# A change to a kernel

A Trainium2 kernel in raw Bass for eight cores. Each change is traced through the code before it is run; then its result is given, and at the end why.

## The inputs

From the reference program:

~~~python
kernel_name = 'mk_sandwich_d1_jaxref_2048_308333'
def setup_inputs(seed: int = 0):
    np.random.seed(seed)
    _w = jnp.asarray
    def _L0_attn_setup():
        import jax, jax.numpy as jnp
        import numpy as np
        B, S, DM = (2, 2048, 2048)
        H, KVH, HD = (16, 4, 128)
        REP = H // KVH
        ROPE_BASE = 10000.0
        EPS = 1e-06
        def _rope_tables(seq_len, dim):
            inv_freq = 1.0 / ROPE_BASE ** (jnp.arange(0, dim, 2, dtype=jnp.float32) / dim)
            t = jnp.arange(seq_len, dtype=jnp.float32)
            freqs = jnp.outer(t, inv_freq)
            emb = jnp.concatenate([freqs, freqs], -1)
            return (jnp.cos(emb), jnp.sin(emb))
        def _rotate_half(x):
            d = x.shape[-1] // 2
            return jnp.concatenate([-x[..., d:], x[..., :d]], axis=-1)
        key = jax.random.key(seed)
        k0, k1, k2, k3, k4 = jax.random.split(key, 5)
        w = lambda k, o, i: jax.random.normal(k, (o, i), jnp.float32) * (1.0 / np.sqrt(i))
        return {'x': jax.random.normal(k0, (B, S, DM), jnp.float32), 'Wq': w(k1, H * HD, DM), 'Wk': w(k2, KVH * HD, DM), 'Wv': w(k3, KVH * HD, DM), 'Wo': w(k4, DM, H * HD)}
    _L0_attn_in = _L0_attn_setup()
    def _L0_ffn_setup():
        import jax, jax.numpy as jnp
        import numpy as np
        EPS = 1e-08
        def _quantize(w):
            gamma = jnp.mean(jnp.abs(w))
            return jnp.clip(jnp.round(w / (gamma + EPS)), -1.0, 1.0)
        def _bitlinear(x, w):
            return jnp.matmul(x, _quantize(w).T)
        key = jax.random.key(seed)
        k1, k2, k3, k4 = jax.random.split(key, 4)
        d, h = (2048, 5632)
        x = jax.random.normal(k1, (4, 2048, d), dtype=jnp.float32)
        w1 = jax.random.normal(k2, (h, d), dtype=jnp.float32)
        w2 = jax.random.normal(k3, (h, d), dtype=jnp.float32)
        w3 = jax.random.normal(k4, (d, h), dtype=jnp.float32)
        return {'x': x, 'w1': w1, 'w2': w2, 'w3': w3}
    _L0_ffn_in = _L0_ffn_setup()
    _d = {
        "L0_attn_x": _L0_attn_in["x"],
        "L0_attn_Wq": _L0_attn_in["Wq"],
        "L0_attn_Wk": _L0_attn_in["Wk"],
        "L0_attn_Wv": _L0_attn_in["Wv"],
        "L0_attn_Wo": _L0_attn_in["Wo"],
        "L0_ffn_w1": _L0_ffn_in["w1"],
        "L0_ffn_w2": _L0_ffn_in["w2"],
        "L0_ffn_w3": _L0_ffn_in["w3"],
    }
    _x0 = _d["L0_attn_x"]
    _d["L0_attn_x"] = jax.random.normal(jax.random.fold_in(jax.random.key(seed), 1), (8, 2048, 2048), dtype=_x0.dtype)
    del _x0
    return _d
~~~

## The kernel

This version passes the check below. Parts that the changes do not touch are left out, as marked.

~~~python
import numpy as np
import ml_dtypes
from contextlib import ExitStack
import concourse.bass as bass
import concourse.mybir as mybir
from concourse.bass_utils import run_bass_kernel_spmd
from concourse.alu_op_type import AluOpType as OP
F32 = mybir.dt.float32
BF16 = mybir.dt.bfloat16
FP8 = mybir.dt.float8e4
AF = mybir.ActivationFunctionType
AXL = mybir.AxisListType
BF = ml_dtypes.bfloat16
S, D, HD = 2048, 2048, 128
NT = 16
HFF = 5632
NHC = HFF // 128
NW = HFF * D
# ... lines 19 to 24 stand in the diff
KF = 131072
VT = 147456
RING = 163840
WB = 180224
CS = 188416
TMP = 196608
FIX = 208896
W3Q = 65536
HIDO = 155648
QS = 188416
SB = 200704
SIG = 204800
HID0 = 163840
HID1 = 0
X1D = 24576
OD = 40960
class Pieces:
    def __init__(self):
        self.rows = []
        self.at = {}
# ... lines 45 to 51 stand in the diff
            self.at.setdefault(place, []).append(n)
            tot[eng] += 1
            self.cnt.append(dict(tot))
            if kind != "gam":
                self.cast[(kind, idx)] = tot[eng]
        def gamma(place, engs):
            for e in engs:
                k = next(gam, None)
                if k is not None:
                    put(place, e, "gam", k)
        for c in range(8):
            put(("x", 0), "A", "wv", c)
# ... lines 64 to 70 stand in the diff
            if 13 <= r < 17:
                strip = r - 13
            elif 29 <= r < 33:
                strip = 4 + r - 29
            elif 45 <= r < 49:
                strip = 8 + r - 45
            elif 56 <= r < 60:
                strip = 12 + r - 56
            if strip is not None:
                put(("u", r), "A", "wq", 2 * strip)
                put(("u", r), "A", "wq", 2 * strip + 1)
                gamma(("u", r), "D")
            elif r >= 68:
# ... lines 84 to 97 stand in the diff
PC = Pieces()
NPC = len(PC.rows)
NRA, NRD = PC.cnt[-1]["A"], PC.cnt[-1]["D"]
def q_unit(r):
    if r < 16:
        return r % 4, r // 4
# ... lines 104 to 122 stand in the diff
            sl = n % 2 if n < 4 else (n - 2) % 3
            seen[sl] += 1
            self.slot.append(sl)
            self.use.append(seen[sl])
            self.prev.append(last[sl])
            last[sl] = n
# ... lines 129 to 135 stand in the diff
def build_nc():
    nc = bass.Bass("TRN2", target_bir_lowering=False)
    def ext(name, shape, dt=F32):
        return nc.dram_tensor(name, shape, dt, kind="ExternalInput").ap()
    x0 = ext("x0", [S, D])
    wqk = ext("wqk", [20, 2, 128, 1024])
    wv = ext("wv", [8, 128, 1024])
    wo = ext("wo", [16, 2, 128, 1024])
    w1s = ext("w1s", [NHC, 128, 2048])
    w2s = ext("w2s", [NHC, 128, 2048])
    w3s = ext("w3s", [NHC, 128, 2048])
    cosd = ext("cosd", [128, S], BF16)
    sind = ext("sind", [128, S], BF16)
    cst = ext("cst", [128, 512], BF16)
    y = nc.dram_tensor("y", [S, D], F32, kind="ExternalOutput").ap()
    x1s = nc.dram_tensor("x1s", [S, D], F32, kind="Internal").ap()
    hids = nc.dram_tensor("hids", [8, 128, NHC, 256], BF16, kind="Internal").ap()
    with ExitStack() as ctx:
        big = ctx.enter_context(nc.sbuf_tensor("arena", [128, ARENA_F32], F32))
        psa = ctx.enter_context(nc.psum_tensor("psa", [128, 2048], F32))
        psb = ctx.enter_context(nc.psum_tensor("psb", [128, 2048], F32))
        arena = big[:]
        def sem(name):
            return ctx.enter_context(nc.semaphore(name))
        def f32(off, cols):
            return arena[:, off // 4:off // 4 + cols]
# ... lines 162 to 165 left out
        def bank(k, c0=0, n=512):
            t = psa if k < 4 else psb
            return t[:, 512 * (k % 4) + c0:512 * (k % 4) + c0 + n]
        def bank16(k):
            return bank(k).bitcast(BF16)
        def after(eng, s, n):
            if n > 0:
                eng.wait_ge(s, n)
# ... lines 174 to 192 left out
        gcol = f32(FIX + 1024, 220)
        onesf = f32(FIX + 1904, 128)
        stats = [f32(FIX + 2416 + 96 * n, 24) for n in range(2)]
        col = f32(FIX + 2608, 64)
        mv = [col[:, 2 * n:2 * n + 2] for n in range(2)]
        lnv = [col[:, 4 + n:5 + n] for n in range(2)]
        rstd = [col[:, 6 + n:7 + n] for n in range(2)]
        mv2, lnv2, rstd2 = col[:, 8:10], col[:, 10:11], col[:, 11:12]
        nmr = col[:, 12:13]
        eps_ln, eps_ln4, eps_at = col[:, 13:14], col[:, 14:15], col[:, 15:16]
        gsum = col[:, 16:19]
        thr = col[:, 20:26]
        wo_t = b16(XN, 16 * 2048).rearrange("p (c o) -> p c o", o=2048)
        ob = [f32(KF + 8192 * n, 2048) for n in range(2)]
        xr = [f32(VT + 8192 * n, 2048) for n in range(2)]
        cring = [f32(RING + 8192 * n, 2048) for n in range(3)]
# ... lines 209 to 214 stand in the diff
                b16(HID1, NHC * 256).rearrange("p (h t) -> p h t", t=256)]
        x1d = [f32(X1D + 8192 * n, 2048) for n in range(2)]
        od = [f32(OD + 8192 * n, 2048) for n in range(2)]
        def strip(g, h):
            if g == 3:
                return b16([WB, WB + 4096, KF, KF + 4096][h], 2048)
            return b16(49152 + 4096 * h, 2048)
        def unit_strip(r):
            return strip(None if r < 16 else (r - 16) // 16, r % 4)
        def qchunk(g, i):
            return q_all[:, 4 * g:4 * g + 4, 128 * i:128 * i + 128]
        def hv(ap):
            return ap.rearrange("p (h t) -> p h t", t=128)
        x_ld = [sem(f"x_ld{n}") for n in range(4)]
        c_ld = sem("cst_ld")
        cs_ld = sem("cossin_ld")
        r_ld = [sem(f"ring_ld{n}") for n in range(4)]
        r_act, r_dve = sem("ring_act"), sem("ring_dve")
        setup = sem("setup")
        a_bn, a_stat, a_ln, a_rstd = sem("a_bn"), sem("a_stat"), sem("a_ln"), sem("a_rstd")
        a_xn, a_tr, a_xnt = sem("a_xn"), sem("a_tr"), sem("a_xnt")
        a_pv, a_v = sem("a_pv"), sem("a_v")
        a_p, a_qb, a_cs, a_rot = sem("a_p"), sem("a_qb"), sem("a_cs"), sem("a_rot")
        a_exp, a_min, a_fin = sem("a_exp"), sem("a_min"), sem("a_fin")
        t_s, t_m, t_nd, t_ln, t_x = sem("t_s"), sem("t_m"), sem("t_nd"), sem("t_ln"), sem("t_x")
        t_o, t_sc, t_st = sem("t_o"), sem("t_sc"), sem("t_st")
        t_kt, t_ke = sem("t_kt"), sem("t_ke")
        xr_ld = [sem(f"xr_ld{n}") for n in range(2)]
        x1_st = [sem(f"x1_st{n}") for n in range(2)]
        b_u, b_cp, b_bn, b_st1, b_ln1 = sem("b_u"), sem("b_cp"), sem("b_bn"), sem("b_st1"), sem("b_ln1")
        b_r1, b_nm, b_xb, b_x1 = sem("b_r1"), sem("b_nm"), sem("b_xb"), sem("b_x1")
        b_bn2, b_st2, b_ln2, b_r2 = sem("b_bn2"), sem("b_st2"), sem("b_ln2"), sem("b_r2")
# ... lines 247 to 253 stand in the diff
        h_first = sem("hid_first")
        x1_ld = [sem(f"x1_ld{n}") for n in range(2)]
# ... lines 256 to 261 stand in the diff
        ND = [sum(parts(t) for t in range(k)) for k in range(NT + 1)]
        block = ctx.enter_context(nc.Block())
        @block.sync
        def _(sp):
            def load_piece(n):
                _, kind, k = PC.rows[n]
                if kind == "wv":
                    src = wv[k]
                elif kind == "wk":
                    src = wqk[k // 2, k % 2]
                elif kind == "wq":
                    src = wqk[4 + k // 2, k % 2]
                elif kind == "wo":
                    src = wo[k // 2, k % 2]
                else:
                    w = w1s if k < 88 else w2s
                    src = w[(k % 88) // 2, :, 1024 * (k % 2):1024 * (k % 2) + 1024]
                if n >= 4:
                    if PC.rows[n - 4][0] == "A":
                        sp.wait_ge(r_act, PC.cnt[n - 4]["A"])
                    else:
                        sp.wait_ge(r_dve, PC.cnt[n - 4]["D"])
                sp.dma_start(out=ring[n % 4], in_=src).then_inc(r_ld[n % 4], 16)
            def load_pieces(place):
                for n in PC.at.get(place, []):
                    load_piece(n)
            sp.dma_start(out=cst_t, in_=cst).then_inc(c_ld, 16)
            load_pieces(("x", 0))
            for i in range(1, NT):
                if i == 8:
                    sp.dma_start(out=cos_t, in_=cosd).then_inc(cs_ld, 16)
                if i == 9:
                    sp.dma_start(out=sin_t, in_=sind).then_inc(cs_ld, 16)
                load_pieces(("x", i))
            for r in range(NU):
                load_pieces(("u", r))
            for n in range(4):
                load_pieces(("t", n))
# ... lines 300 to 306 stand in the diff
                if p is None:
                    if SC.slot[n] < 2:
                        sp.wait_ge(r_act, NRA)
# ... lines 310 to 315 stand in the diff
                    sp.wait_ge(c_sgn, SC.signs[SC.rows[p]])
                sl = SC.slot[n]
                sp.dma_start(out=cring[sl], in_=src).then_inc(s_ld[sl], 16)
            for i in range(NT):
                load_pieces(("b", i))
            for n in range(len(SC.rows)):
                load_strip(n)
            def load_x1(t):
                if t < 2:
                    sp.wait_ge(c_u, len(UNITS))
                    sp.wait_ge(x1_st[t], 128)
                else:
                    sp.wait_ge(d_y, ND[t - 1])
                sp.dma_start(out=x1d[t % 2], in_=x1s[128 * t:128 * t + 128, :]).then_inc(x1_ld[t % 2], 16)
            sp.wait_ge(h_st[0], 16 * 20)
            sp.wait_ge(h_st[1], 16 * 20)
            sp.wait_ge(c_sgn, 2 * NHC + NHC)
            sp.dma_start(out=hbuf[0][:, 0:40], in_=hids[0, :, 0:40]).then_inc(h_first, 16)
            sp.wait_ge(h_st[0], 16 * 22)
            sp.wait_ge(h_st[1], 16 * 22)
            sp.dma_start(out=hbuf[0][:, 40:44], in_=hids[0, :, 40:44]).then_inc(h_ld[0], 16)
            load_x1(0)
            sp.dma_start(out=hbuf[1], in_=hids[1]).then_inc(h_ld[1], 16)
            load_x1(1)
            for t in range(2, NT):
                if t % 2 == 0 and t + 2 < NT:
                    sp.wait_ge(d_u, 4 * t)
                    sp.dma_start(out=hbuf[(t // 2 + 1) % 2], in_=hids[t // 2 + 1]).then_inc(
                        h_ld[(t // 2 + 1) % 2], 16)
                load_x1(t)
            sp.wait_ge(y_st[0], 16 * 8)
            sp.wait_ge(y_st[1], 16 * (7 + 4))
        @block.gpsimd
        def _(pool):
            for i in range(NT):
                after(pool, a_xn, i - 3)
# ... lines 352 to 355 left out
            for i in range(NT):
                pool.wait_ge(b_x1, i + 1)
                pool.dma_start(out=x1s[128 * i:128 * i + 128, :], in_=ob[i % 2]).then_inc(x1_st[i % 2], 16)
# ... lines 359 to 361 left out
            for hc in range(NHC):
                pool.wait_ge(c_hid, 4 * hc + 4)
                pool.dma_start(out=hids[:, :, hc, :].rearrange("a p t -> p a t"),
                               in_=hout[hc % 2].rearrange("p (a t) -> p a t", t=256)).then_inc(h_st[hc % 2], 16)
            for t in range(NT):
                n = D // parts(t)
# ... lines 368 to 372 left out
        def _(pe):
            def transposes(src, banks, s, first_wait):
                for half in range(2):
                    first_wait(half)
                    for k in range(8):
                        d = 8 * half + k
                        mm = pe.transpose(bank16(banks[half])[:, 128 * k:128 * k + 128],
                                          src[:, 128 * d:128 * d + 128], ident)
                    mm.then_inc(s, 1)
            def t1(i):
# ... lines 383 to 385 left out
                def banks_free(half):
                    after(pe, a_xnt, 2 * (i - 2) + half + 1)
                transposes(xnb[i % 2], (4, 5) if i % 2 == 0 else (6, 7), a_tr, banks_free)
            def v_unit(i):
                pe.wait_ge(a_xnt, 2 * i + 2)
                if i == 0:
                    pe.wait_ge(r_act, PC.cast[("wv", 7)])
                after(pe, a_v, i - 1)
                for d in range(16):
                    mm = pe.matmul(bank(i % 2), xn_all[:, i // 4, d, 128 * (i % 4):128 * (i % 4) + 128],
                                   wvb[:, 512 * d:512 * d + 512], start=(d == 0), stop=(d == 15))
                mm.then_inc(a_pv, 1)
# ... lines 398 to 402 left out
            def unit_mms(r, d0, d1):
                w = unit_strip(r)
                tb = q_unit(r)[1]
                for d in range(d0, d1):
                    mm = pe.matmul(bank(r % 2), w[:, 128 * d:128 * d + 128], xn_all[:, tb, d],
                                   start=(d == 0), stop=(d == 15))
                return mm
            def rot(r):
                pe.wait_ge(a_cs, r + 1)
                after(pe, a_fin, r)
                pe.matmul(bank(2), ident, qc, start=True, stop=False)
                pe.matmul(bank(2), perm, qs, start=False, stop=True).then_inc(a_rot, 1)
            def scores(j):
                g, i = j // 16, j % 16
                pe.wait_ge(a_fin, 16 + 16 * g + 4 * (i // 4) + 4)
                after(pe, t_m, j)
                pe.matmul(bank(3), kf_all[:, g, 128 * i:128 * i + 128], qchunk(g, i),
                          start=True, stop=True).then_inc(t_s, 1)
            def state(j):
# ... lines 422 to 428 left out
                pe.matmul(bank(6, 0, 128), kt, v_all[:, i, 128 * g:128 * g + 128],
                          start=(i == 0), stop=False, skip_group_check=True)
                pe.matmul(bank(6, 128, 128), kt, ones,
                          start=False, stop=False, skip_group_check=True).then_inc(t_sc, 1)
            def num_den(j):
                g, i = j // 16, j % 16
                pe.wait_ge(t_m, j + 1)
                after(pe, t_o, j)
                if i > 0:
                    pe.wait_ge(t_st, upd_count(j - 1))
                pe.matmul(bank(4), v_all[:, i, 128 * g:128 * g + 128], sm[j % 2],
                          start=True, stop=(i == 0))
                if i > 0:
                    pe.matmul(bank(4), st[(j - 1) % 2][:, 0:128], qchunk(g, i), start=False, stop=True)
                after(pe, t_x, j)
                mm = pe.matmul(bank(5), ones, sm[j % 2], start=True, stop=(i == 0))
                if i > 0:
                    mm = pe.matmul(bank(5), st[(j - 1) % 2][:, 128:256], qchunk(g, i),
                                   start=False, stop=True)
                mm.then_inc(t_nd, 1)
            def k_tokens(b):
                after(pe, t_ke, b)
                pe.wait_ge(a_fin, 16)
                for k in range(4):
                    i = 4 * (b % 4) + k
                    mm = pe.transpose(bank16(7)[:, 128 * k:128 * k + 128],
                                      kf_all[:, b // 4, 128 * i:128 * i + 128], ident)
                mm.then_inc(t_kt, 1)
            for r in range(NU):
                sidx, tb = q_unit(r)
                if r < 16:
                    pe.wait_ge(r_act, PC.cast[("wk", 2 * sidx + 1)])
                    pe.wait_ge(a_xnt, 8 * tb + 8)
                elif tb == 0:
                    pe.wait_ge(r_act, PC.cast[("wq", 2 * (sidx - 4) + 1)])
# ... lines 464 to 483 left out
            def wo_mm(i, oc, b, u):
                return pe.matmul(bank(BR[u % 6]), q_all[:, oc, 128 * i:128 * i + 128],
# ... lines 486 to 488 left out
            for n in range(7):
# ... lines 490 to 502 left out
                for oc in range(oc_next, oc_next + (4 if n == 6 else 2)):
                    pe.wait_ge(r_act, PC.cast[("wo", 2 * oc + 1)])
                    for b in ([0, 1, 3] if n == 0 else range(4)):
                        mm = wo_mm(0, oc, b, b)
                        if oc == 15:
                            mm.then_inc(b_u, 1)
                oc_next += 2
            def t2(i, banks):
                pe.wait_ge(b_xn, i + 1)
                def banks_free(half):
                    after(pe, b_xnt, 2 * (i - 1) + half + 1)
                transposes(xn2[i % 2], banks, b_tr, banks_free)
            xn2 = xnb
            for i in range(1, NT):
                if i == 1:
                    pe.wait_ge(t_o, 64)
                    pe.wait_ge(t_m, 64)
                for b in range(4):
                    u = 4 * i + b
                    after(pe, b_cp, u - 5)
                    for oc in range(16):
                        mm = wo_mm(i, oc, b, u)
                    mm.then_inc(b_u, 1)
                if i == 1:
                    pe.wait_ge(t_x, 64)
                    pe.wait_ge(t_st, 60)
# ... lines 529 to 565 stand in the diff
                return pe.matmul(bank(4 * (t % 2) + b), hbuf[(t // 2) % 2][:, hc, 128 * (t % 2):128 * (t % 2) + 128],
                                 w3q[:, hc, 512 * b:512 * b + 512], start=(hc == 0), stop=(hc == NHC - 1))
            for t in range(NT):
                if t == 0:
                    pe.wait_ge(c_sig, 4 * NHC)
                    pe.wait_ge(c_q, 3 * NHC)
                    pe.wait_ge(h_first, 16)
                    for hc in range(NHC):
                        if hc == 40:
                            pe.wait_ge(h_ld[0], 16)
                        for b in range(4):
                            mm = ffn2_mm(0, b, hc)
                            if hc == NHC - 1:
                                mm.then_inc(d_u, 1)
# ... lines 580 to 583 left out
                if t == 1:
                    pe.wait_ge(c_hid, 4 * NHC)
                for b in range(4):
                    after(pe, d_cp, 4 * (t - 2) + b + 1)
                    for hc in range(NHC):
                        mm = ffn2_mm(t, b, hc)
                    mm.then_inc(d_u, 1)
        @block.scalar
        def _(act):
            def use_pieces(place):
                for n in PC.of(place, "A"):
                    _, kind, k = PC.rows[n]
                    act.wait_ge(r_ld[n % 4], 16 * (n // 4 + 1))
                    src = ring[n % 4]
                    if kind == "gam":
                        act.activation(src, src, AF.Abs, accum_out=gcol[:, k:k + 1]).then_inc(r_act, 1)
                        continue
                    if kind == "wv":
                        dst = wvb[:, 1024 * k:1024 * k + 1024]
                    elif kind == "wk":
                        dst = strip(None, k // 2)[:, 1024 * (k % 2):1024 * (k % 2) + 1024]
                    elif kind == "wq":
# ... lines 606 to 608 left out
                        elif h < 2:
# ... lines 610 to 616 left out
                    act.copy(dst, src).then_inc(r_act, 1)
# ... lines 618 to 627 left out
            def copy_v(i):
                act.wait_ge(a_pv, i + 1)
                act.copy(v_all[:, i], bank(i % 2)).then_inc(a_v, 1)
# ... lines 631 to 642 left out
            def copy_qb(r):
                act.wait_ge(a_p, r + 1)
                after(act, a_cs, r - 1)
                act.copy(qb[r % 2], bank(r % 2)).then_inc(a_qb, 1)
            def exp_r(r):
                act.wait_ge(a_rot, r + 1)
                after(act, a_fin, r)
                act.activation(ex, bank(2), AF.Exp).then_inc(a_exp, 1)
            def recip(j):
                act.wait_ge(t_nd, j + 1)
                after(act, t_o, j)
                act.activation(rc, bank(5), AF.Ln, bias=eps_at).then_inc(t_ln, 1)
# ... lines 655 to 664 left out
            def copy_o(i, b):
                u = 4 * i + b
                act.wait_ge(b_u, u + 1)
                if b == 0:
                    if i < 2:
                        act.wait_ge(t_s, 64)
                    else:
                        act.wait_ge(x1_st[i % 2], 16 * (i // 2))
                        act.wait_ge(b_xn, i - 1)
                act.copy(ob[i % 2][:, 512 * b:512 * b + 512], bank(BR[u % 6])).then_inc(b_cp, 1)
# ... lines 675 to 683 left out
            def rstd_x1(i):
                act.wait_ge(b_st2, i + 1)
                act.activation(lnv2, mv2[:, 1:2], AF.Ln, bias=eps_ln4, scale=4.0).then_inc(b_ln2, 1)
                act.wait_ge(b_ln2, i + 1)
                act.activation(rstd2, lnv2, AF.Exp, scale=-0.5).then_inc(b_r2, 1)
            def evict2(i):
                for half in range(2):
                    act.wait_ge(b_tr, 2 * i + half + 1)
                    act.copy(q_all[:, 8 * half:8 * half + 8, 128 * i:128 * i + 128],
                             hv(bank16(((5, 6) if i < 15 else (3, 7))[half]))).then_inc(b_xnt, 1)
            def signs(row):
                kind, k = row
                n = SC.n[row]
                c = SC.signs[row]
# ... lines 698 to 713 stand in the diff
                after(act, c_q, c - 1)
                act.activation(sb, src, AF.Sign, bias=thr[:, 2 * w + 1:2 * w + 2]).then_inc(c_sgn, 1)
            for b in range(4):
                copy_o(0, b)
            use_pieces(("b", 0))
            for i in range(1, NT + 1):
                rstd_o(i - 1)
                if i >= 2:
                    evict2(i - 2)
                x_bias(i - 1)
                if i < NT:
                    copy_o(i, 0)
                    copy_o(i, 1)
                rstd_x1(i - 1)
                if i < NT:
                    copy_o(i, 2)
                    copy_o(i, 3)
                    use_pieces(("b", i))
                if i >= 14:
                    signs(("q", i - 14))
# ... lines 734 to 754 stand in the diff
                if b == 0:
                    after(act, y_st[t % 2], 16 * (t // 2))
                    if t < 2:
                        act.wait_ge(c_u, len(UNITS))
                act.copy(od[t % 2][:, 512 * b:512 * b + 512], bank(4 * (t % 2) + b)).then_inc(d_cp, 1)
            def rstd_d(t):
                act.wait_ge(d_st, t + 1)
                act.activation(lnv[0], mv[0][:, 1:2], AF.Ln, bias=eps_ln4).then_inc(d_ln, 1)
                act.wait_ge(d_ln, t + 1)
                act.activation(rstd[0], lnv[0], AF.Exp, scale=-0.5).then_inc(d_r, 1)
            def bias_d(t):
                act.wait_ge(d_nm, t + 1)
                act.wait_ge(x1_ld[t % 2], 16 * (t // 2 + 1))
                n = D // parts(t)
                for c in range(0, D, n):
# ... lines 770 to 781 left out
        def _(dve):
# ... lines 783 to 785 left out
            dve.memset(gcol, 0.0)
            dve.memset(onesf, 1.0).then_inc(setup, 1)
            def use_pieces(place):
                for n in PC.of(place, "D"):
                    k = PC.rows[n][2]
                    dve.wait_ge(r_ld[n % 4], 16 * (n // 4 + 1))
                    dve.reduce_sum(gcol[:, k:k + 1], ring[n % 4], axis=AXL.X,
                                   apply_absolute_value=True).then_inc(r_dve, 1)
            def bn(src, st_, b, s):
                return dve.bn_stats(st_[:, 6 * b:6 * b + 6], src[:, 512 * b:512 * b + 512]).then_inc(s, 1)
# ... lines 796 to 801 left out
            def norm1(i):
                dve.wait_ge(a_rstd, i + 1)
                after(dve, a_tr, 2 * (i - 1))
                dve.tensor_scalar(xnb[i % 2], xb[i % 4], mv[i % 2][:, 0:1], rstd[i % 2],
                                  OP.subtract, OP.mult).then_inc(a_xn, 1)
# ... lines 807 to 812 left out
            def cos_sin(r):
                tb = q_unit(r)[1]
# ... lines 815 to 817 left out
                after(dve, a_rot, r)
                dve.tensor_tensor(qc, qb[r % 2], cos_t[:, 512 * tb:512 * tb + 512], OP.mult)
                dve.tensor_tensor(qs, qb[r % 2], sin_t[:, 512 * tb:512 * tb + 512], OP.mult).then_inc(a_cs, 1)
            def clip(r):
                dve.wait_ge(a_exp, r + 1)
                dve.tensor_scalar(ex, ex, 1.0, None, OP.min).then_inc(a_min, 1)
            def elu1(r):
                sidx, tb = q_unit(r)
                dst = (kf_all[:, sidx] if sidx < 4 else q_all[:, sidx - 4])[:, 512 * tb:512 * tb + 512]
                dve.wait_ge(a_min, r + 1)
                dve.scalar_tensor_tensor(dst, bank(2), 1.0, ex, OP.add, OP.max).then_inc(a_fin, 1)
            def masked(j):
                dve.wait_ge(t_s, j + 1)
                after(dve, t_nd, j - 1)
                dve.tensor_tensor(hv(sm[j % 2]), hv(bank(3)),
                                  mask[:, None, :].to_broadcast([128, 4, 128]), OP.mult).then_inc(t_m, 1)
            def state_copy(j):
# ... lines 835 to 837 left out
                after(dve, t_nd, j)
                dve.tensor_copy(st[j % 2], bank(6, 0, 256)).then_inc(t_st, 1)
            def attn_out(j):
                dve.wait_ge(t_x, j + 1)
                dve.tensor_tensor(qchunk(j // 16, j % 16), hv(bank(4)), hv(rc), OP.mult).then_inc(t_o, 1)
            def k_tokens(b):
                dve.wait_ge(t_kt, b + 1)
                after(dve, t_sc, upd_count(4 * b - 5) if b >= 2 else 0)
# ... lines 846 to 864 left out
            def stat_o(i, b):
                dve.wait_ge(b_cp, 4 * i + b + 1)
                bn(ob[i % 2], stats[0], b, b_bn)
            def aggr_o(i):
                dve.wait_ge(b_bn, 4 * i + 4)
                dve.bn_aggr(mv[0], stats[0]).then_inc(b_st1, 1)
            def neg_mean(i):
                dve.wait_ge(b_r1, i + 1)
                dve.tensor_scalar(nmr, mv[0][:, 0:1], rstd[0], -1.0, OP.mult, OP.mult).then_inc(b_nm, 1)
            def x1_tile(i):
                dve.wait_ge(b_xb, i + 1)
                dve.scalar_tensor_tensor(ob[i % 2], ob[i % 2], rstd[0], xr[i % 2],
                                         OP.mult, OP.add).then_inc(b_x1, 1)
                dve.wait_ge(b_x1, i + 1)
                for b in range(4):
# ... lines 880 to 885 stand in the diff
                    dve.wait_ge(b_tr, 2 * (i - 1))
                else:
                    dve.wait_ge(a_p, NU)
                dve.tensor_scalar(xnb[i % 2], ob[i % 2], mv2[:, 0:1], rstd2,
                                  OP.subtract, OP.mult).then_inc(b_xn, 1)
            for b in range(3):
                stat_o(0, b)
            use_pieces(("b", 0))
            for i in range(1, NT + 1):
                stat_o(i - 1, 3)
                aggr_o(i - 1)
                neg_mean(i - 1)
                x1_tile(i - 1)
                if i < NT:
                    stat_o(i, 0)
                    stat_o(i, 1)
                norm2(i - 1)
                if i < NT:
# ... lines 904 to 921 stand in the diff
                    dve.tensor_tensor(qst[s % 3], qst[s % 3], sb, OP.add).then_inc(c_q, 1)
            def add_signs(row):
                dve.wait_ge(c_sgn, SC.signs[row])
                dst = qst[row[1] % 3] if row[0] == "q" else w3q[:, row[1]]
# ... lines 926 to 962 stand in the diff
                bn(od[t % 2], stats[0], b, d_bn)
            def finish(t):
                dve.wait_ge(d_bn, 4 * t + 4)
                dve.bn_aggr(mv[0], stats[0]).then_inc(d_st, 1)
                dve.wait_ge(d_r, t + 1)
                dve.tensor_scalar(nmr, mv[0][:, 0:1], rstd[0], -1.0, OP.mult, OP.mult).then_inc(d_nm, 1)
                n = D // parts(t)
                for k in range(parts(t)):
                    dve.wait_ge(d_xb, ND[t] + k + 1)
                    dve.scalar_tensor_tensor(od[t % 2][:, n * k:n * k + n], od[t % 2][:, n * k:n * k + n],
                                             rstd[0], x1d[t % 2][:, n * k:n * k + n],
                                             OP.mult, OP.add).then_inc(d_y, 1)
            for t in range(NT):
                for b in range(4):
# ... lines 977 to 979 left out
def _host_pack(Wq, Wk, Wv, Wo, w1, w2, w3):
# ... lines 981 to 987 left out
    w1p = np.ascontiguousarray(
        f(w1).reshape(NHC, 128, 16, 128).transpose(0, 3, 2, 1)).reshape(NHC, 128, 2048)
    w2p = np.ascontiguousarray(
        f(w2).reshape(NHC, 128, 16, 128).transpose(0, 3, 2, 1)).reshape(NHC, 128, 2048)
    w3p = np.ascontiguousarray(f(w3).reshape(D, NHC, 128).transpose(1, 2, 0))
# ... lines 993 to 1007 left out
def kernel(L0_attn_x, L0_attn_Wq, L0_attn_Wk, L0_attn_Wv, L0_attn_Wo,
# ... lines 1009 to 1014 left out
    shared = dict(wqk=wqk, wv=wvp, wo=wop, w1s=w1p, w2s=w2p, w3s=w3p, cosd=cos, sind=sin, cst=cst)
    in_maps = [dict(x0=np.ascontiguousarray(x[c]), **shared) for c in range(8)]
    res = run_bass_kernel_spmd(nc, in_maps, core_ids=list(range(8)))
    return np.stack([np.asarray(r["y"], np.float32) for r in res.results], 0)
~~~

## The check

Each version is built for the chip and then run in the instruction-level simulator with its race detector on. The run must end, and the outputs must be finite and agree with the reference within bounds. A version can fail by a data race, a semaphore race, a deadlock, NaN or inf, wrong values, a read of memory that it has not written, or a refusal by the build. The simulator fills memory that was never written with NaN and refuses most reads of bytes that still belong to an earlier tile.

## Change 1, to the kernel above

~~~diff
--- before.py
+++ after.py
@@ -19,6 +19,8 @@
 EPS_LN, EPS_ATT, EPS_Q = 1e-5, 1e-6, 1e-8
 NU = 80
 LAG = 22
+NA = 10
+NW2A = 28
 ARENA_F32 = 52984
 Q0 = 0
 XN = 65536
@@ -45,7 +47,7 @@
         self.cnt = []
         self.cast = {}
         tot = {"A": 0, "D": 0}
-        gam = iter(range(176))
+        gam = iter(range(88 + 2 * NW2A))
         def put(place, eng, kind, idx):
             n = len(self.rows)
             self.rows.append((eng, kind, idx))
@@ -64,7 +66,7 @@
         for i in range(1, NT):
             if 4 <= i < 12:
                 put(("x", i), "A", "wk", i - 4)
-            if i >= 6:
+            if i >= 8:
                 gamma(("x", i), "A")
         for r in range(NU):
             strip = None
@@ -84,14 +86,14 @@
                 put(("u", r), "A", "wo", 2 * (r - 68))
                 put(("u", r), "A", "wo", 2 * (r - 68) + 1)
             elif r >= LAG and r % 2:
-                gamma(("u", r), "ADA")
+                gamma(("u", r), "A")
             else:
                 gamma(("u", r), "AD")
         for n in range(4):
             put(("t", n), "A", "wo", 24 + 2 * n)
             put(("t", n), "A", "wo", 25 + 2 * n)
         for i in range(NT):
-            gamma(("b", i), "ADA")
+            gamma(("b", i), "ADA" if i % 2 == 0 else "AD")
         assert next(gam, None) is None
     def of(self, place, eng):
         return [n for n in self.at.get(place, []) if self.rows[n][0] == eng]
@@ -104,19 +106,35 @@
     return 4 + 4 * ((r - 16) // 16) + r % 4, (r // 4) % 4
 def upd_count(j):
     return 15 * (j // 16) + min(j % 16 + 1, 15)
-UNITS = [(0, 0), (0, 1), (0, 2), (1, 0), (1, 1), (1, 2), (0, 3), (1, 3)]
-for _s in range(2, 2 * NHC):
+SEQ = ([2 * h for h in range(NA)] + [2 * h + 1 for h in range(NA)] + list(range(2 * NA, 2 * NHC)))
+POS = {s: p for p, s in enumerate(SEQ)}
+UNITS = [(0, 0), (0, 1), (0, 2), (2, 0), (2, 1), (2, 2), (0, 3), (2, 3)]
+for _s in SEQ[2:]:
     UNITS += [(_s, _t) for _t in range(4)]
 UIDX = {u: n for n, u in enumerate(UNITS)}
-G3_AT = {h: [k for k in range(3 * h, 3 * h + 3) if k < NHC] for h in range(15)}
-Q3_AT = {16 + h: [2 * h, 2 * h + 1] for h in range(22)}
+GATES = [(s // 2, t) for s, t in UNITS if s % 2 == 0]
+GIDX = {g: n for n, g in enumerate(GATES)}
+def unit_bank(s, tb):
+    return 4 * ((s // 2 if s // 2 < NA else s) % 2) + tb
+PREV_USER = {}
+_last = {}
+for _u in UNITS:
+    PREV_USER[_u] = _last.get(unit_bank(*_u))
+    _last[unit_bank(*_u)] = _u
+NG2 = NHC - NW2A
+G2_AT = {p: [NW2A + 2 * p, NW2A + 2 * p + 1] for p in range(NG2 // 2)}
+G3_AT = {p: [k for k in range(3 * (p - 10) // 2, 3 * (p - 9) // 2) if k < NHC] for p in range(10, 40)}
+P_G2, P_G3 = 8, 40
+Q3_AT = {p: [p - 42] for p in range(42, 42 + NHC)}
 class Strips:
     def __init__(self):
         self.rows = [("q", 0), ("q", 1), ("q", 2), ("q", 3)]
-        for h in range(NHC):
-            self.rows += [("g", k) for k in G3_AT.get(h, [])]
-            self.rows += [("w", k) for k in Q3_AT.get(h, [])]
-            self.rows += [("q", 2 * h + 4 + k) for k in range(2) if h + 2 < NHC]
+        for p in range(2 * NHC):
+            self.rows += [("h", k) for k in G2_AT.get(p, [])]
+            self.rows += [("g", k) for k in G3_AT.get(p, [])]
+            self.rows += [("w", k) for k in Q3_AT.get(p + 1, [])]
+            if p + 4 < 2 * NHC:
+                self.rows.append(("q", p + 4))
         self.slot, self.use, self.prev = [], [], []
         seen, last = [0, 0, 0], [None, None, None]
         for n in range(len(self.rows)):
@@ -129,7 +147,7 @@
         self.n = {row: n for n, row in enumerate(self.rows)}
         self.signs, c = {}, 0
         for row in self.rows:
-            if row[0] != "g":
+            if row[0] in "qw":
                 c += 1
                 self.signs[row] = c
 SC = Strips()
@@ -209,6 +227,7 @@
         qst = [b16(QS + 4096 * n, 2048) for n in range(3)]
         sb = b16(SB, 2048)
         sig = [f32(SIG + 2048 * n, 512) for n in range(2)]
+        gate = [f32(W3Q + 8192 * n, 2048) for n in range(NA)]
         hout = [b16(HIDO + 4096 * n, 2048) for n in range(2)]
         w3q = f8(W3Q, NHC * 2048).rearrange("p (h o) -> p h o", o=2048)
         hbuf = [b16(HID0, NHC * 256).rearrange("p (h t) -> p h t", t=256),
@@ -247,7 +266,7 @@
         b_xn, b_tr, b_xnt = sem("b_xn"), sem("b_tr"), sem("b_xnt")
         g_sum, g_mm, g_thr = sem("g_sum"), sem("g_mm"), sem("g_thr")
         s_ld = [sem(f"strip_ld{n}") for n in range(3)]
-        c_sgn, c_q, c_g3 = sem("c_sgn"), sem("c_q"), sem("c_g3")
+        c_sgn, c_q, c_g2, c_g3 = sem("c_sgn"), sem("c_q"), sem("c_g2"), sem("c_g3")
         c_u, c_sig, c_hid = sem("c_u"), sem("c_sig"), sem("c_hid")
         h_st = [sem(f"hid_st{n}") for n in range(2)]
         h_ld = [sem(f"hid_ld{n}") for n in range(2)]
@@ -256,6 +275,10 @@
         d_u, d_cp, d_bn, d_st, d_ln = sem("d_u"), sem("d_cp"), sem("d_bn"), sem("d_st"), sem("d_ln")
         d_r, d_nm, d_xb, d_y = sem("d_r"), sem("d_nm"), sem("d_xb"), sem("d_y")
         y_st = [sem(f"y_st{n}") for n in range(2)]
+        def gate_tile(hc, tb):
+            if hc < NA:
+                return gate[hc][:, 512 * tb:512 * tb + 512]
+            return sig[(4 * hc + tb) % 2]
         BR = [0, 1, 2, 7, 3, 4]
         def parts(t):
             return 4 if t == NT - 1 else 1
@@ -300,7 +323,9 @@
             def load_strip(n):
                 kind, k = SC.rows[n]
                 if kind == "q":
-                    src = (w1s if k % 2 == 0 else w2s)[k // 2]
+                    src = (w1s if SEQ[k] % 2 == 0 else w2s)[SEQ[k] // 2]
+                elif kind == "h":
+                    src = w2s[k]
                 else:
                     src = w3s[k]
                 p = SC.prev[n]
@@ -310,6 +335,8 @@
                         sp.wait_ge(r_dve, NRD)
                     else:
                         sp.wait_ge(b_tr, 32)
+                elif SC.rows[p][0] == "h":
+                    sp.wait_ge(c_g2, SC.rows[p][1] - NW2A + 1)
                 elif SC.rows[p][0] == "g":
                     sp.wait_ge(c_g3, SC.rows[p][1] + 1)
                 else:
@@ -529,37 +556,43 @@
                 if i == 13:
                     pe.wait_ge(b_xnt, 24)
                     pe.wait_ge(g_sum, 1)
-                    pe.matmul(bank(5, 0, 2), onesf, gsum[:, 0:2], start=True, stop=True).then_inc(g_mm, 1)
+                    pe.matmul(bank(5, 0, 1), onesf, gsum[:, 0:1], start=True, stop=True).then_inc(g_mm, 1)
                     pe.wait_ge(g_thr, 1)
                 t2(i - 1, (5, 6))
             for s, tb in UNITS:
-                hc, k = s // 2, s % 2
-                if (s, tb) == (1, 1):
+                p = POS[s]
+                if (s, tb) == (2, 1):
                     t2(15, (3, 7))
                 if (s, tb) == (0, 0):
                     pe.wait_ge(b_xnt, 24)
-                if (s, tb) == (1, 1):
+                if (s, tb) == (2, 1):
                     pe.wait_ge(b_xnt, 30)
                 if (s, tb) == (0, 3):
                     pe.wait_ge(b_xnt, 32)
-                if s == 0:
-                    if tb < 3:
-                        pe.wait_ge(b_cp, 61 + tb)
+                if s == 0 and tb < 3:
+                    pe.wait_ge(b_cp, 61 + tb)
                 if tb == 0:
-                    pe.wait_ge(c_q, SC.signs[("q", s)])
-                if hc >= 1:
-                    if k == 0:
-                        pe.wait_ge(c_sig, 4 * (hc - 1) + tb + 1)
+                    pe.wait_ge(c_q, SC.signs[("q", p)])
+                prev = PREV_USER[(s, tb)]
+                if prev is not None:
+                    if prev[0] % 2 == 0:
+                        pe.wait_ge(c_sig, GIDX[(prev[0] // 2, tb)] + 1)
                     else:
-                        pe.wait_ge(c_hid, 4 * (hc - 1) + tb + 1)
-                if hc == 15 and k == 0 and tb == 2:
-                    pe.wait_ge(c_hid, 4 * (hc - 1) + 1)
+                        pe.wait_ge(c_hid, 4 * (prev[0] // 2) + tb + 1)
+                if p == P_G2 and tb == 2:
+                    pe.wait_ge(c_sig, GIDX[(p - 1, 0)] + 1)
                     pe.wait_ge(g_sum, 2)
+                    pe.matmul(bank(4, 0, 1), onesf, gsum[:, 1:2], start=True, stop=True).then_inc(g_mm, 1)
+                if p == P_G2 + 1 and tb == 0:
+                    pe.wait_ge(g_thr, 2)
+                if p == P_G3 and tb == 2:
+                    pe.wait_ge(c_hid, 4 * (p // 2 - 1) + 1)
+                    pe.wait_ge(g_sum, 3)
                     pe.matmul(bank(4, 0, 1), onesf, gsum[:, 2:3], start=True, stop=True).then_inc(g_mm, 1)
-                if hc == 15 and k == 1 and tb == 0:
-                    pe.wait_ge(g_thr, 2)
+                if p == P_G3 + 1 and tb == 0:
+                    pe.wait_ge(g_thr, 3)
                 for d in range(16):
-                    mm = pe.matmul(bank(4 * k + tb), qst[s % 3][:, 128 * d:128 * d + 128],
+                    mm = pe.matmul(bank(unit_bank(s, tb)), qst[p % 3][:, 128 * d:128 * d + 128],
                                    q_all[:, d, 512 * tb:512 * tb + 512], start=(d == 0), stop=(d == 15))
                 mm.then_inc(c_u, 1)
             def ffn2_mm(t, b, hc):
@@ -698,16 +731,19 @@
                 act.wait_ge(s_ld[SC.slot[n]], 16 * SC.use[n])
                 src = cring[SC.slot[n]]
                 if kind == "q":
-                    w = k % 2
+                    w = SEQ[k] % 2
                     if k == 0:
                         act.wait_ge(g_thr, 1)
+                    if k == NA:
+                        act.wait_ge(g_thr, 2)
                     if k >= 3:
-                        act.wait_ge(c_u, max(UIDX[(k - 3, t)] for t in range(4)) + 1)
+                        act.wait_ge(c_u, max(UIDX[(SEQ[k - 3], t)] for t in range(4)) + 1)
                     dst = qst[k % 3]
                 else:
                     w = 2
                     if k == 0:
-                        act.wait_ge(g_thr, 2)
+                        act.wait_ge(g_thr, 3)
+                        act.wait_ge(c_hid, 4 * NA)
                     dst = w3q[:, k]
                 act.activation(dst, src, AF.Sign, bias=thr[:, 2 * w:2 * w + 1],
                                saturate=False if kind == "w" else None)
@@ -734,21 +770,30 @@
             def sigmoid(hc, tb):
                 n = 4 * hc + tb
                 act.wait_ge(c_u, UIDX[(2 * hc, tb)] + 1)
-                after(act, c_hid, n - 1)
-                act.activation(sig[n % 2], bank(tb), AF.Sigmoid).then_inc(c_sig, 1)
+                if hc >= NA:
+                    act.wait_ge(c_hid, n - 1)
+                if (hc, tb) in ((8, 0), (9, 0)):
+                    act.wait_ge(x1_st[hc - 8], 128)
+                act.activation(gate_tile(hc, tb), bank(unit_bank(2 * hc, tb)), AF.Sigmoid).then_inc(c_sig, 1)
+            for tb in range(3):
+                sigmoid(0, tb)
             evict2(15)
-            for hc in range(NHC):
-                for tb in range(2):
-                    sigmoid(hc, tb)
-                if hc == 0:
-                    signs(("q", 3))
-                else:
-                    for k in range(2):
-                        if hc + 1 < NHC:
-                            signs(("q", 2 * hc + 2 + k))
-                for tb in range(2, 4):
-                    sigmoid(hc, tb)
-                for k in Q3_AT.get(hc, []):
+            for hc, tb in GATES[3:8]:
+                sigmoid(hc, tb)
+            for p in range(1, 2 * NHC):
+                hc = SEQ[p] // 2
+                if p >= 2 and SEQ[p] % 2 == 0:
+                    sigmoid(hc, 0)
+                    sigmoid(hc, 1)
+                elif p > 2 * NA:
+                    sigmoid(hc, 2)
+                    sigmoid(hc, 3)
+                if p + 2 < 2 * NHC:
+                    signs(("q", p + 2))
+                if 2 <= p < NA:
+                    sigmoid(hc, 2)
+                    sigmoid(hc, 3)
+                for k in Q3_AT.get(p, []):
                     signs(("w", k))
             def copy_d(t, b):
                 act.wait_ge(d_u, 4 * t + b + 1)
@@ -880,6 +925,12 @@
                     bn(ob[i % 2], stats[1], b, b_bn2)
                 dve.wait_ge(b_bn2, 4 * i + 4)
                 dve.bn_aggr(mv2, stats[1]).then_inc(b_st2, 1)
+            def threshold(w, bk, n):
+                dve.wait_ge(g_mm, n)
+                dve.tensor_scalar(thr[:, 2 * w:2 * w + 1], bank(bk, 0, 1), 0.5 / NW, 0.5 * EPS_Q,
+                                  OP.mult, OP.add)
+                dve.tensor_scalar(thr[:, 2 * w + 1:2 * w + 2], bank(bk, 0, 1), -0.5 / NW, -0.5 * EPS_Q,
+                                  OP.mult, OP.add).then_inc(g_thr, 1)
             def norm2(i):
                 dve.wait_ge(b_r2, i + 1)
                 if i >= 2:
@@ -904,18 +955,12 @@
                     stat_o(i, 2)
                     use_pieces(("b", i))
                 if i == 12:
-                    dve.wait_ge(r_act, NRA)
-                    dve.wait_ge(r_dve, NRD)
-                    dve.reduce_sum(gsum[:, 0:1], gcol[:, 0:88], axis=AXL.X)
-                    dve.reduce_sum(gsum[:, 1:2], gcol[:, 88:176], axis=AXL.X).then_inc(g_sum, 1)
+                    last = max(n for n in range(NPC) if PC.rows[n][1:] == ("gam", 87))
+                    dve.wait_ge(r_act, PC.cnt[last]["A"])
+                    dve.wait_ge(r_dve, PC.cnt[last]["D"])
+                    dve.reduce_sum(gsum[:, 0:1], gcol[:, 0:88], axis=AXL.X).then_inc(g_sum, 1)
                 if i == 13:
-                    dve.wait_ge(g_mm, 1)
-                    for w in range(2):
-                        for sgn in range(2):
-                            f = 0.5 - sgn
-                            ins = dve.tensor_scalar(thr[:, 2 * w + sgn:2 * w + sgn + 1], bank(5, w, 1),
-                                                    f / NW, f * EPS_Q, OP.mult, OP.add)
-                    ins.then_inc(g_thr, 1)
+                    threshold(0, 5, 1)
                 if i >= 14:
                     s = i - 14
                     dve.wait_ge(c_sgn, SC.signs[("q", s)])
@@ -926,37 +971,44 @@
                 dve.tensor_tensor(dst, dst, sb, OP.add,
                                   saturate=None if row[0] == "q" else False).then_inc(c_q, 1)
             def hidden(hc, tb):
-                n = 4 * hc + tb
                 dve.wait_ge(c_u, UIDX[(2 * hc + 1, tb)] + 1)
-                dve.wait_ge(c_sig, n + 1)
+                dve.wait_ge(c_sig, GIDX[(hc, tb)] + 1)
                 if tb == 0:
                     after(dve, h_st[hc % 2], 16 * (hc // 2))
-                dve.tensor_tensor(hout[hc % 2][:, 512 * tb:512 * tb + 512], bank(4 + tb), sig[n % 2],
-                                  OP.mult).then_inc(c_hid, 1)
-            for hc in range(NHC):
-                hidden(hc, 0)
-                hidden(hc, 1)
-                if hc == 0:
-                    add_signs(("q", 3))
-                else:
-                    for k in range(2):
-                        if hc + 1 < NHC:
-                            add_signs(("q", 2 * hc + 2 + k))
-                hidden(hc, 2)
-                hidden(hc, 3)
-                for k in G3_AT.get(hc, []):
-                    n = SC.n[("g", k)]
-                    dve.wait_ge(s_ld[SC.slot[n]], 16 * SC.use[n])
-                    dve.reduce_sum(gcol[:, 176 + k:177 + k], cring[SC.slot[n]], axis=AXL.X,
-                                   apply_absolute_value=True).then_inc(c_g3, 1)
-                if hc == 14:
+                dve.tensor_tensor(hout[hc % 2][:, 512 * tb:512 * tb + 512], bank(unit_bank(2 * hc + 1, tb)),
+                                  gate_tile(hc, tb), OP.mult).then_inc(c_hid, 1)
+            def abs_sum(row, c, done):
+                n = SC.n[row]
+                dve.wait_ge(s_ld[SC.slot[n]], 16 * SC.use[n])
+                dve.reduce_sum(gcol[:, c:c + 1], cring[SC.slot[n]], axis=AXL.X,
+                               apply_absolute_value=True).then_inc(done, 1)
+            for p in range(2 * NHC):
+                hc, value = SEQ[p] // 2, SEQ[p] % 2 == 1
+                if value:
+                    hidden(hc, 0)
+                    hidden(hc, 1)
+                if p == P_G2:
+                    threshold(1, 4, 2)
+                if p >= 1 and p + 2 < 2 * NHC:
+                    add_signs(("q", p + 2))
+                if value:
+                    hidden(hc, 2)
+                    hidden(hc, 3)
+                for k in G2_AT.get(p, []):
+                    abs_sum(("h", k), 88 + 2 * NW2A + k - NW2A, c_g2)
+                for k in G3_AT.get(p, []):
+                    abs_sum(("g", k), 176 + k, c_g3)
+                if p == P_G2 - 1:
+                    dve.wait_ge(r_act, NRA)
+                    dve.wait_ge(r_dve, NRD)
+                    dve.wait_ge(c_g2, NG2)
+                    dve.reduce_sum(gsum[:, 1:2], gcol[:, 88:176], axis=AXL.X).then_inc(g_sum, 1)
+                if p == P_G3 - 1:
                     dve.wait_ge(c_g3, NHC)
                     dve.reduce_sum(gsum[:, 2:3], gcol[:, 176:220], axis=AXL.X).then_inc(g_sum, 1)
-                    dve.wait_ge(g_mm, 2)
-                    dve.tensor_scalar(thr[:, 4:5], bank(4, 0, 1), 0.5 / NW, 0.5 * EPS_Q, OP.mult, OP.add)
-                    dve.tensor_scalar(thr[:, 5:6], bank(4, 0, 1), -0.5 / NW, -0.5 * EPS_Q,
-                                      OP.mult, OP.add).then_inc(g_thr, 1)
-                for k in Q3_AT.get(hc, []):
+                if p == P_G3:
+                    threshold(2, 4, 3)
+                for k in Q3_AT.get(p, []):
                     add_signs(("w", k))
             def stat_d(t, b):
                 dve.wait_ge(d_cp, 4 * t + b + 1)
~~~

### Trace

1. Hunks in order.
- Constants `NA=10`, `NW2A=28`.
- Pieces: 88+56 gammas, with new places.
- `SEQ`, `POS`, `UNITS`, `unit_bank`, `PREV_USER`; rows "h", "g", "w", "q"; `signs` counts only q and w.
- `gate[0..9]` at `W3Q + 8192*n`; semaphore `c_g2`; `gate_tile`.
- SP: source of "q" and "h", wait on `c_g2`.
- PE: three threshold matmuls (bank 5, then bank 4 twice), new unit banks and waits.
- ACT: `signs` waits, `sigmoid` into `gate_tile`, new order.
- DVE: `threshold`, split `gsum`, new p loop.

2. Gamma count. x8..x15 give 8. Rounds u: 16 strip rounds give 16; 18 other rounds below 22 give 36; of the 34 from 22 to 67, 17 odd give 17 and 17 even give 34. That is 111. b gives up to 5 per pair, so 144 is reached at b12 (30 by b11, plus 3). The assert holds. Every w1 gamma lies in the u phase, and `last` finds ("gam", 87). At i=12 `dve.wait_ge(r_act, PC.cnt[last]["A"])` and its r_dve twin cover columns 0:88; later gammas write other columns.

3. Columns of gcol. Pieces 88..143 read `w2s[(k % 88) // 2]`, strips 0..27. Rows "h" 28..43 go to 88+56+k-28 = 144..159. Columns 160..175 keep `dve.memset(gcol, 0.0)`. The sum over 88:176 waits NRA, NRD and `c_g2` 16, and G2_AT p=0..7 supplies two each. No strip is missed or doubled.

4. Gate memory. gate 0..9 is bytes 65536..147456. `wo_t` is 65536..131072, so gates 0..7 lie on it. Could a late wo matmul still read? `sigmoid` waits c_u, incremented on PE after all wo matmuls, and the Trainium skill's TensorE page says MATMULs complete in program order. Gates 8 and 9 are exactly ob[0] and ob[1]. Stores: `act.wait_ge(x1_st[hc - 8], 128)`, eight stores of 16 each. DVE reads of ob end at norm2(15), then b_xn 16, t2(15), and c_u. All readers precede the write.

5. w3q over the gates. w0 is signed at ACT p=42 after `act.wait_ge(c_hid, 4 * NA)`. Values of hc 0..9 are positions 10..19, and c_hid runs in hc order, so 40 means every gate is consumed.

6. First units. Order: (0,0) (0,1) (0,2) (2,0) then t2(15), (2,1) (2,2) (0,3) (2,3). Banks are 0,1,2,4, then t2 in 3 and 7, then 5,6,3,7. Is bank 4 free? Its last wo user is u=59 (59%6=5), and b_cp 61 was waited at (0,0). Banks 5,6 held t2(14): `pe.wait_ge(b_xnt, 30)`. Banks 3,7 held t2(15): b_xnt 32 before (0,3), and (2,3) follows it. ACT runs sigmoid(0,0..2), evict2(15), then GATES[3:8] = (1,0) (1,1) (1,2) (0,3) (1,3), the order of c_u. No cycle arises, since evict2(15) needs only t2(15), which waits on no new sigmoid.

7. Later banks. p=8 (hc 8) uses 0..3, p=9 uses 4..7; p=10 (value 0) uses 0..3 and waits c_sig of (8,tb); p=19 uses 4..7; p=20 (s=20) uses 0..3 after `c_hid` of value 8; p=21 uses 4..7 after value 9. At the end s=86 uses 0..3 and s=87 uses 4..7, matching the FFN2 waits c_sig 176 and c_hid 176.

8. Threshold 2. At p=8, tb=2 PE waits GIDX[(7,0)]+1, the reader of bank 4, and g_sum 2. DVE reads bank 4 at p=8; PE's next bank 4 write, p=9 tb=0, waits g_thr 2. Threshold 3: p=40 waits c_hid 4*19+1 = 77, hidden(19,0), and p=41 waits g_thr 3. SEQ[40]=40, so unit 40 is in banks 0..3. No collision.

9. Strip slots and SP order. Rows 4+3p for p<8: even h in slot 2, odd h in slot 0, q(p+4) in slot 1. h28 waits b_tr 32; h29 waits signs of q2; h30 waits c_g2 1. At p=7, SP loads q10 first, which waits signs of q9. ACT p=7 gives that, needing unit 7 (q7, added at DVE p=5), c_u of unit 6 and q8 added at DVE p=6. Then h42, h43 load and DVE p=7 finishes g_sum 2 while PE stands at p=8 tb=2. PE has by then issued (16,0) and (16,1), so ACT's sigmoid(8,0..1) is served. signs(q10) waits g_thr 2, which DVE raises at p=8 before add_signs(q10). No cycle.

10. Middle rows. p=11: g1 in slot 0 waits signs of q13 (ACT p=11), g2 in slot 1 waits c_g3 1 (DVE p=10), and DVE p=11 consumes both after add_signs(q13). p=13: g4 waits signs of q15, given at ACT p=13, whose c_q need is q14 from DVE p=12. From p=21, ACT sigmoid(10,2) waits c_hid 41, raised by hidden(10,0) ahead of DVE's add_signs(q23). G3_AT p=10..39 covers 0..43, so c_g3 reaches 44 at p=39.

11. Sign numbering. Rows around p=41: q44, w0, q45, w1; ACT: p=42 q44, w0; p=43 q45, w1. The end is q86, w42, q87, w43 on both sides. DVE follows the same order, q0..q2 coming from its earlier loop. The total of 132 meets `2 * NHC + NHC`, and c_q 3*NHC.

12. qst reuse: slot k%3 with `UIDX[(SEQ[k - 3], t)]` maxed over t; PE reads `qst[p % 3]`. Weight choice: SEQ[0..9] are even (w=0), and q10 = s 1 waits g_thr 2. sig reuse: n=40 waits c_hid 39, and later n waits the reader of n-2. Gate tiles are written once.

13. c_sig counting. For hc≥2 GIDX is 4hc+tb and ACT follows it: pairs split around signs for p 2..9, and across p=20/21 onward up to sigmoid(43,3) at p=87. hidden waits `GIDX[(hc, tb)] + 1`, closing every gate read.

14. Threshold arithmetic: ±0.5/NW and ±0.5·EPS_Q as before; separate thr columns. Both tensor_scalar writes precede the increment on one in-order VectorE queue.

15. Weighing. No fault was met. The riskiest new access is gates 8 and 9 over ob, closed by `act.wait_ge(x1_st[hc - 8], 128)` together with c_u. What remains open is only left-out layout lines and cast placement. The forecast is that the version should pass.

Verdict before the run: it passes the check (chance of passing: 88 in 100).

### Result

The version passed the check. It also gave the right result on a Trainium2 chip.

## Why change 1 passed

A near version failed with a data race:

~~~text
RaceCondition: Single-core race (core 0)
WRITE(arena) without proper synchronization with prior op READ(arena) that updates x1_st0 to 128, but this WRITE only waited on x1_st0 >= 112. The prior op is SDMA packets on SWDGE queue 0 (qPoolDynamic) engines 0,1,2,3,4,5,6,7,8,9,10,11,12,13,14,15 (#46 on engine 0).
Prior Instruction I-1011 :  PL DMACopy out=[dt.float32@x1s_set+3670016:[[2048, 128], [1, 2048]]] in=[dt.float32@arena_set+32768:[[52984, 128], [1, 2048]]] queue=qPoolDynamic mode=Copy oob_is_err=True cce_op=AluOpType.bypass single_packet=False ant_dge_precooked=False  update:S[x1_st0]+=16
[cut]
~~~

From that version to this one:

~~~diff
--- before.py
+++ after.py
@@ -773,4 +773,6 @@
                 if hc >= NA:
                     act.wait_ge(c_hid, n - 1)
+                if (hc, tb) in ((8, 0), (9, 0)):
+                    act.wait_ge(x1_st[hc - 8], 128)
                 act.activation(gate_tile(hc, tb), bank(unit_bank(2 * hc, tb)), AF.Sigmoid).then_inc(c_sig, 1)
             for tb in range(3):
@@ -780,13 +782,16 @@
                 sigmoid(hc, tb)
             for p in range(1, 2 * NHC):
-                gate_here = p >= 2 and SEQ[p] % 2 == 0
-                if gate_here:
-                    sigmoid(SEQ[p] // 2, 0)
-                    sigmoid(SEQ[p] // 2, 1)
+                hc = SEQ[p] // 2
+                if p >= 2 and SEQ[p] % 2 == 0:
+                    sigmoid(hc, 0)
+                    sigmoid(hc, 1)
+                elif p > 2 * NA:
+                    sigmoid(hc, 2)
+                    sigmoid(hc, 3)
                 if p + 2 < 2 * NHC:
                     signs(("q", p + 2))
-                if gate_here:
-                    sigmoid(SEQ[p] // 2, 2)
-                    sigmoid(SEQ[p] // 2, 3)
+                if 2 <= p < NA:
+                    sigmoid(hc, 2)
+                    sigmoid(hc, 3)
                 for k in Q3_AT.get(p, []):
                     signs(("w", k))
@@ -983,4 +988,6 @@
                     hidden(hc, 0)
                     hidden(hc, 1)
+                if p == P_G2:
+                    threshold(1, 4, 2)
                 if p >= 1 and p + 2 < 2 * NHC:
                     add_signs(("q", p + 2))
@@ -997,6 +1004,4 @@
                     dve.wait_ge(c_g2, NG2)
                     dve.reduce_sum(gsum[:, 1:2], gcol[:, 88:176], axis=AXL.X).then_inc(g_sum, 1)
-                if p == P_G2:
-                    threshold(1, 4, 2)
                 if p == P_G3 - 1:
                     dve.wait_ge(c_g3, NHC)
~~~

The tightest spot is the memory under the new gate tiles. `gate[8]` starts at 65536 + 8·8192 = 131072, which is `KF`, so it is exactly `ob[0]`; `gate[9]` is `ob[1]`. The pool queue stores both to `x1s`.

The near version's message matches this. The write had waited only for `x1_st0 >= 112`. That is what `copy_o(14, 0)` leaves behind (16·7). The racing read is the store of tile 14: `x1s` offset 3670016 = 1792·2048, taken from arena element 32768, byte 131072, and it raises `x1_st0` to 128. The message does not print the writing instruction; it is very likely `sigmoid(8, 0)`.

The passing version adds `act.wait_ge(x1_st[hc - 8], 128)` for (8,0) and (9,0). 128 is all eight stores of 16, and ACT issues the later tiles of each gate behind that wait. The deciding rule comes from the message and the DMA page of the Trainium skill: a DMA's data is done only at its full completion count. In the printed code, nothing in PE's `c_u` chain waits for that store. The reads of `ob` by compute engines are closed by `b_xn` 16, then `t2(15)`, then `c_u`.

The diff's other hunks moved code too; what each alone would cause was not run.

The trace in hindsight. The forecast was right. Step 4 decided it: gates 8 and 9 named as `ob[0]` and `ob[1]`, with the `x1_st` wait of 128 as the closing line. The near version's message confirms that pair for gate 8.

Step 2 is false in "Every w1 gamma lies in the u phase": gammas 0..7 are placed at x8..x15, and only 8..87 fall among the u rounds. The conclusion stands, since `last` is gamma 87. Its count of 111 before the b places and 144 in all recounts correctly, as do the slots, banks and semaphore values of steps 7 to 13.

Step 15 left layout lines and cast placement open; the pass settles them for the simulator, and the chip gave the right result in its own run.

To carry over. When new tiles are laid over a buffer that a DMA stores out, compare byte ranges and check that the first overwrite waits for the last store's full count, because an earlier reuse wait (112 here) stops one store short.
